# A change to a kernel

A Trainium2 kernel in raw Bass. Each change is traced through the code before it is run; then its result is given, and at the end why.

## The inputs

From the reference program:

~~~python
kernel_name = 'mk_gnn_resnorm_d2_gnn_r8_87a663'
~~~

The reference program's inputs, by name, type and shape:

~~~text
x: float32 [12500, 64]
src: int32 [200000]
dst: int32 [200000]
edge_attr_16: float32 [200000, 16]
L0_gnn_Wf1: float32 [128, 64]
L0_gnn_bf1: float32 [64]
L0_gnn_Ws1: float32 [128, 64]
L0_gnn_bs1: float32 [64]
L0_gnn_Wf2: float32 [128, 64]
L0_gnn_bf2: float32 [64]
L0_gnn_Ws2: float32 [128, 64]
L0_gnn_bs2: float32 [64]
L1_gnn_W0: float32 [64, 64]
L1_gnn_We0: float32 [16, 64]
L1_gnn_as0: float32 [1, 1, 64]
L1_gnn_ad0: float32 [1, 1, 64]
L1_gnn_ae0: float32 [1, 1, 64]
L1_gnn_b0: float32 [64]
L1_gnn_g0: float32 [64]
L1_gnn_beta0: float32 [64]
L1_gnn_W1: float32 [64, 64]
L1_gnn_We1: float32 [16, 64]
L1_gnn_as1: float32 [1, 1, 64]
L1_gnn_ad1: float32 [1, 1, 64]
L1_gnn_ae1: float32 [1, 1, 64]
L1_gnn_b1: float32 [64]
L1_gnn_gf: float32 [64]
L1_gnn_betaf: float32 [64]
~~~

## The kernel

This version passes the check below. Parts that the changes do not touch are left out, as marked.

~~~python
from contextlib import ExitStack
import concourse.bass as bass
from concourse import mybir
from concourse.alu_op_type import AluOpType as ALU
F32 = mybir.dt.float32
BF16 = mybir.dt.bfloat16
I32 = mybir.dt.int32
ACT = mybir.ActivationFunctionType
AX = mybir.AxisListType
ds = bass.ds
P = 128
N = 12500
E = 200000
C = 64
D = 16
NB = -(-N // P)
# ... lines 17 to 20 left out
STEPS = NBATCH * P
GROUP = 4
UNROLL = 4
OCT = 8
STORE_UNITS = 2
CHUNKS = ((0, 32), (32, 64), (64, 88), (88, NB))
ITER = GROUP * UNROLL
UNIT = 2 * GROUP
UNITS = STEPS // UNIT
BUNITS = P // UNIT
SETS = 2
CG_UNROLL = 4
# ... lines 33 to 35 left out
CH = NBATCH
# ... lines 37 to 39 left out
TW = C + 1
ACC_ROW, TAB_ROW, SPREAD_ROW, SPAN_ROW = 0, 32, 64, 96
HALF = P // 2
PARTS = 3
SLOT = 8
# ... lines 45 to 50 left out
def wait(eng, sem, value):
    if isinstance(value, int) and value <= 0:
        return
    eng.wait_ge(sem, value)
def flat(ap):
    return ap.rearrange("p o c -> p (o c)")
class Core:
    def __init__(self, nc, ctx):
# ... lines 59 to 67 left out
        self.big = sb("big", [P, BIG + NB * C])
        self.node_a = self.big[:, BIG:BIG + NB * C].rearrange("p (b c) -> p b c", c=C)
# ... lines 70 to 78 left out
        self.onehot = sb("onehot", [P, UNROLL, GROUP, P])
        self.onehot_t = sb("onehot_t", [P, 2, GROUP, P])
        self.msg = sb("msg", [P, UNROLL, GROUP, AW])
        self.work = sb("work", [P, 18 * P + 16])
# ... lines 83 to 94 left out
        self.wc = self.small[:, 0:8 * C].rearrange("p (l c) -> p l c", l=2)
        self.bias = sb("bias", [P, 2, 2 * C])
        self.gw = sb("gw", [P, 2, C + 2])
        self.gvec = sb("gvec", [P, 6, C])
        self.pairs = [ctx.enter_context(nc.psum_tensor(f"bank{2 * i}{2 * i + 1}", [P, 2, 512], F32)) for i in range(4)]
        self.psum = [self.pairs[i // 2][:, i % 2, :] for i in range(8)]
        self.zero_bf = sb("zero_bf", [1, P], BF16)
        self.edge_rows = [nc.dram_tensor(f"edge_rows{b}", (2 * P if b else P, RW), F32, kind="Internal").ap() for b in range(NBATCH)]
        self.q_table = nc.dram_tensor("q_table", (NB * P, 2 * C), F32, kind="Internal").ap()
# ... lines 104 to 110 left out
    def sem(self, name):
        handle = self.cur[0].enter_context(self.nc.semaphore(name))
        self.cur[1].append(handle)
        return handle
# ... lines 115 to 120 left out
class Chain:
    def __init__(self, eng, sem, base=0):
        self.eng, self.sem, self.base, self.n = eng, sem, base, 0
    def __call__(self, ins):
        self.n += 1
        ins.then_inc(self.sem, 1)
        self.eng.wait_ge(self.sem, self.base + self.n)
def load_nodes(eng, dst, x, sem):
    full = (NB - 1) * P
    eng.dma_start(dst[:, 0:NB - 1, :], x[0:full, :].rearrange("(b p) c -> p b c", p=P)).then_inc(sem, 16)
    eng.dma_start(dst[0:LAST, NB - 1, :], x[full:N, :]).then_inc(sem, 16)
def setup(k, a):
    nc = k.nc
    k.next_stage()
    s_const, s_pad, s_int = k.sem("set_const"), k.sem("set_pad"), k.sem("set_int")
    s_we, s_w, s_x, s_ea = k.sem("set_edge_weights"), k.sem("set_weights"), k.sem("set_x"), [k.sem("set_ea0"), k.sem("set_ea1")]
    s_rows, s_thr, s_cmp, s_cnt = k.sem("set_rows"), k.sem("set_thr"), k.sem("set_cmp"), k.sem("set_cnt")
    s_trow, s_tcol, s_tidx = k.sem("set_trow"), k.sem("set_tcol"), k.sem("set_tidx")
    s_part, s_blank_ea, s_store = k.sem("set_part"), k.sem("set_blank_ea"), [k.sem("set_store0"), k.sem("set_store1")]
    s_g, s_rel, s_tr, s_out = k.setup_rows, k.sem("set_rel"), k.sem("set_tr"), k.sem("set_out")
# ... lines 141 to 146 stand in the diff
    at += CH * P
    sint = k.big[:, at:at + CH * P].bitcast(I32).rearrange("p (c e) -> p c e", e=P)
    at += CH * P
    ea = [words.rearrange("p (c e d) -> p c e d", c=2, d=D) for words in (k.big[:, at:at + 2 * P * D], k.wide[:, 8000:8000 + 2 * P * D])]
    neigh = k.work[:, 0:2 * CH].bitcast(I32).rearrange("p (c w) -> p c w", w=2)
    blk = k.work[:, 32:32 + CH].bitcast(I32)
    thr = k.work[:, 48:48 + CH]
    tile1 = k.work[:, 64:64 + CH]
    step_col = k.work[:, 80:80 + CH]
    tcol = k.work[:, 96:96 + CH]
    tidx = k.work[:, 112:112 + CH].bitcast(I32)
    off = k.work[:, 128:128 + CH]
    first = k.work[:, 146:146 + CH]
    ones_bf = k.work[:, 144:145].bitcast(BF16)[:, 0:1]
    vb = k.work[:, 160:160 + 2 * D].rearrange("p (l d) -> p l d", d=D)
    wet = k.work[0:C, 192:192 + 2 * D].rearrange("p (l d) -> p l d", d=D)
    att = k.work[0:C, 224:230]
    aeb = k.work[0:C, 256:512].rearrange("p (l e) -> p l e", e=P)
    wt = k.work[0:C, 512:512 + 2 * C].rearrange("p (l c) -> p l c", c=C)
    we = k.work[0:D, 640:640 + 2 * C].rearrange("p (l c) -> p l c", c=C)
# ... lines 167 to 169 left out
    base = k.work[0:1, 1024:1024 + UNITS]
    cmp = [k.wide[:, 3 * STEPS + i * STEPS // 2:3 * STEPS + (i + 1) * STEPS // 2].bitcast(BF16) for i in range(2)]
    at = 4 * STEPS
    gath = [k.wide[:, at + i * RW:at + (i + 1) * RW] for i in range(2)]
    at += 2 * RW
    rel = [k.wide[:, at + i * P:at + (i + 1) * P] for i in range(2)]
    rel_bf = [k.onehot[:, 0, i, 0:P // 2].bitcast(BF16) for i in range(2)]
# ... lines 177 to 184 left out
    with nc.Block() as block:
        @block.gpsimd
        def _(pool):
# ... lines 188 to 201 left out
            nc.gpsimd.iota(first, pattern=[[P, CH]], base=-P, channel_multiplier=0, allow_small_or_imprecise_dtypes=True).then_inc(s_const, 1)
# ... lines 203 to 220 left out
        def _(sp):
# ... lines 222 to 236 left out
            load_nodes(sp, k.node_a, a["x"], s_x)
# ... lines 238 to 254 left out
            sp.wait_ge(s_x, 32)
# ... lines 256 to 259 left out
        def _(act):
            def load(duo):
                to, done = ea[duo % 2], s_ea[duo % 2]
                for c in range(2 * duo, min(2 * duo + 2, CH)):
                    t0 = c * P
                    if c < CH - 1:
                        act.dma_start(to[:, c % 2], a["edge_attr_16"][t0 * P:(t0 + P) * P, :].rearrange("(p e) d -> p e d", e=P)).then_inc(done, 16)
                    else:
                        act.dma_start(to[0:part, c % 2], a["edge_attr_16"][t0 * P:FULL * P, :].rearrange("(p e) d -> p e d", e=P)).then_inc(done, 16)
                        act.dma_start(to[part:part + 1, c % 2, 0:tail, :], a["edge_attr_16"][FULL * P:E, :].rearrange("(p e) d -> p e d", p=1)).then_inc(done, 16)
            def w(out, in_, done=s_w):
                act.dma_start(out, in_).then_inc(done, 16)
            act.wait_ge(s_pad, 5)
            for l, we_n in enumerate(("L1_gnn_We0", "L1_gnn_We1")):
                w(we[:, l, :], a[we_n], s_we)
                w(k.gw[0:C, l, 0:C], a[f"L1_gnn_W{l}"], s_we)
                for j, v in enumerate(("as", "ad", "ae")):
                    w(att[:, 3 * l + j:3 * l + j + 1], a[f"L1_gnn_{v}{l}"].rearrange("a h c -> c (a h)"), s_we)
            load(0)
            load(1)
            for l in range(2):
                for h, m in enumerate("fs"):
                    big = a[f"L0_gnn_W{m}{l + 1}"]
                    for half in (slice(0, C), slice(C, 2 * C)):
                        w(k.wc[half, l, h * C:(h + 1) * C], big[0:C, :])
                        w(k.wc[half, l, (2 + h) * C:(3 + h) * C], big[C:2 * C, :])
# ... lines 286 to 291 stand in the diff
                    if duo + 3 == DUOS:
                        act.wait_ge(s_blank_ea, 1)
                    load(duo + 2)
                for b in batches_after(duo):
                    act.wait_ge(s_tr, b + 1)
                    bank = k.psum[b % 2]
                    nc.scalar.activation(k.dst_rel[:, b * P:(b + 1) * P], bank[:, 0:P], ACT.Copy).then_inc(s_out, 1)
# ... lines 299 to 304 stand in the diff
            v.wait_ge(s_const, NCONST)
            nc.vector.tensor_copy(k.ident_bf[:, :], k.ident[:, :])
            v.wait_ge(s_we, 16 * 10)
            for l in range(2):
                link(nc.vector.tensor_copy(aeb[:, l, :], att[:, 3 * l + 2:3 * l + 3].broadcast_to([C, P])))
            v.wait_ge(s_wt, 1)
            nc.vector.tensor_copy(wet.rearrange("p l d -> p (l d)"), k.psum[7][0:C, 0:2 * D]).then_inc(s_wtc, 1)
            nc.vector.tensor_copy(wt.rearrange("p l c -> p (l c)"), k.psum[7][0:C, P:P + 2 * C]).then_inc(s_wtc, 1)
            v.wait_ge(s_wv, 1)
            link(nc.vector.tensor_copy(vb.rearrange("p l d -> p (l d)"), k.psum[6][:, 0:2 * D]))
            for l in range(2):
                link(nc.vector.tensor_copy(k.gw[0:C, l, C:C + 2], k.psum[6][0:C, P + 2 * l:P + 2 * l + 2]))
# ... lines 317 to 330 left out
            for j in range(4):
                link(nc.vector.tensor_copy(t_row[:, j * STEPS // 4:(j + 1) * STEPS // 4], k.psum[2 + j][0:1, 0:STEPS // 4]))
# ... lines 333 to 341 left out
            link(nc.vector.scalar_tensor_tensor(by_unit, by_unit, float(NB - 1), base.unsqueeze(2).broadcast_to([1, UNITS, UNIT]), ALU.min, ALU.subtract))
            link(nc.vector.tensor_scalar(k.offsets[SPAN_ROW:SPAN_ROW + 1, :], b_row, float(P), None, ALU.mult))
            v.wait_ge(s_tcol, 1)
            link(nc.vector.tensor_copy(tcol, k.psum[6][:, 256:256 + CH]))
            link(nc.vector.tensor_scalar(first, first, 0.0, None, ALU.max))
            nc.vector.tensor_tensor(tidx, tcol, first, ALU.subtract).then_inc(s_tidx, 1)
# ... lines 348 to 364 left out
            def keep_src(b):
                v.wait_ge(s_tr, b + 1)
                v.wait_ge(s_out, 3 * b + 3)
                nc.vector.tensor_copy(k.src_idx[:, b * P:(b + 1) * P], k.psum[b % 2][:, P:2 * P]).then_inc(s_src, 1)
# ... lines 369 to 383 left out
        def _(pe):
            pe.wait_ge(s_const, NCONST)
            pe.wait_ge(s_we, 16 * 10)
            for l in range(2):
                nc.tensor.transpose(k.psum[7][0:C, l * D:(l + 1) * D], we[:, l, :], k.ident[0:D, 0:D])
            for l in range(2):
                last = nc.tensor.transpose(k.psum[7][0:C, P + l * C:P + (l + 1) * C], k.gw[0:C, l, 0:C], k.ident[0:C, 0:C])
# ... lines 391 to 393 left out
            for l in range(2):
                nc.tensor.matmul(k.psum[6][:, l * D:(l + 1) * D], aeb[:, l, :], wet[:, l, :], start=True, stop=True)
            for l in range(2):
                last = nc.tensor.matmul(k.psum[6][0:C, P + 2 * l:P + 2 * l + 2], wt[:, l, :], att[:, 3 * l:3 * l + 2], start=True, stop=True)
            last.then_inc(s_wv, 1)
            for c in range(CH):
                pe.wait_ge(s_cmp, c + 1)
                for j in range(4):
                    w = STEPS // 4
                    last = nc.tensor.matmul(k.psum[2 + j][0:1, 0:w], ones_bf, cmp[c % 2][:, j * w:(j + 1) * w], start=c == 0, stop=c == CH - 1)
                last.then_inc(s_cnt, 1)
            pe.wait_ge(s_trow, 1)
            pe.wait_ge(s_ch, 5)
# ... lines 407 to 412 stand in the diff
                wait(pe, s_out, 3 * (b - 1))
                wait(pe, s_src, b - 1)
                g = gath[b % 2]
                for j, m in enumerate((rel[b % 2], g[:, SRC:SRC + P], g[:, AE:AE + P], g[:, AE + P:AE + 2 * P])):
                    last = nc.tensor.transpose(k.psum[b % 2][:, j * P:(j + 1) * P], m, k.ident[:, :])
                last.then_inc(s_tr, 1)
def table_units():
    return [(first, min(OCT, NB - first)) for first in range(0, NB, OCT)]
def turn_units(k, pe, units, s_t, s_tc):
    def turn(u):
        first, count = units[u]
        wait(pe, s_tc, u - 1)
        for j in range(count // 2):
            pair = k.node_a[:, first + 2 * j:first + 2 * j + 2, :].rearrange("p b c -> p (b c)")
# ... lines 427 to 492 stand in the diff
            stores = 0
# ... lines 494 to 500 stand in the diff
def build_onehot(nc, k, to, s):
    return nc.vector.tensor_tensor(to, k.iota[:, :].unsqueeze(1).broadcast_to([P, UNIT, P]),
                                   k.dst_rel[:, ds(s, UNIT)].unsqueeze(2).broadcast_to([P, UNIT, P]), ALU.is_equal)
def load_offsets(k, eng, row, first, count, top):
    _, values = k.nc.values_load_multi_w_load_instructions(
        k.offsets[row:row + 1, ds(first, count)], engines=[eng.engine], min_val=0, max_val=top,
        skip_runtime_bounds_check_because="setup takes the minimum with the last block's offset")
    return values
def open_span(nc, k, pair):
    for half in range(2):
        nc.tensor.matmul(pair[:, half, :].rearrange("p (i c) -> p i c", c=P)[:, :, 0:AW], k.zero_bf[:, :],
                         k.zero_bf[:, 0:AW].unsqueeze(1).broadcast_to([1, GROUP, AW]), start=True, stop=False)
def close_span(nc, k, pair):
    for half in range(2):
        last_one = nc.tensor.matmul(pair[:, half, 0:1], k.zero_bf[:, :], k.zero_bf[:, 0:1], start=False, stop=True)
    return last_one
def counts(eng, first, lo, hi):
    return {c: first + c if isinstance(first, int) else eng.snap(first + c) for c in range(lo, hi + 1)}
def rel_slots(words):
    return [words[:, q * UNIT * P:(q + 1) * UNIT * P].bitcast(BF16) for q in range(2)]
def rel_row(k, pair):
    return k.rel_rows.rearrange("(q s) e -> q (s e)", s=2 * UNIT)[ds(pair, 1), :].broadcast_to([P, 2 * UNIT * P])
# ... lines 523 to 531 left out
def stages(u, first, last, *lagged):
    for lag, stage in lagged:
        c = u - lag
        if not (first and c < 0) and not (last and c >= 0):
            stage(c)
def cg_edges(k, layer):
    nc = k.nc
    k.next_stage()
    n = f"cge{layer}_"
    (s_zero, s_S, s_T, s_X0, s_X, s_ln, s_softf, s_softs, s_sig, s_msg, s_agg, s_acc, s_idx, s_act) = (
        k.sem(n + x) for x in ("zero", "onehot", "onehot_t", "pre_half", "pre", "ln", "soft_f", "soft_s", "sig", "msg", "agg", "acc", "idx", "act"))
    s_row, row_base = k.rows, list(k.row_base)
# ... lines 544 to 550 stand in the diff
    at = CG_UNROLL * GROUP * P
    turned = by_set(k.wide[:, at:at + UNROLL * GROUP * P].rearrange("p (u i c) -> p u i c", u=UNROLL, c=P))
    soft = by_set(k.work[:, 0:UNROLL * GROUP * P].rearrange("p (u i c) -> p u i c", u=UNROLL, c=2 * C))
    onehot, msg = by_set(k.onehot), by_set(k.msg)
    pre = [k.pairs[j][:, :, :].rearrange("p u (i c) -> p (u i) c", c=2 * C) for j in range(SETS)]
# ... lines 556 to 561 stand in the diff
            k.clear_old(sp)
            def fetch(it):
                for q in range(2):
                    wait(sp, s_T, (it - 1) * CG_UNROLL + 2 * q + 2 if not isinstance(it, int) or it else 0)
                    sp.sem_inc(s_turn, 1)
                    sp.dma_start(rel[q], rel_row(k, it * 2 + q)).then_inc(s_rel[q], 16)
            fetch(0)
            with sp.Fori(1, CG_ITERS) as it:
                fetch(it)
        @block.gpsimd
        def _(pool):
            def batch(b):
                for s in range(P):
# ... lines 575 to 585 left out
                    pool.indirect_dma_start(out=ring[:, group % UNROLL, s % GROUP, :], out_offset=None, in_=k.q_table,
                                            in_offset=bass.IndirectOffsetOnAxis(ap=k.idx_stage[:, s:s + 1], axis=0)).then_inc(s_row[group % UNROLL], 16)
            nc.gpsimd.tensor_copy(k.idx_stage[:, 0:HALF], k.src_idx[:, 0:HALF]).then_inc(s_idx, 1)
            batch(0)
            with pool.Fori(1, NBATCH) as b:
                batch(b)
        @block.vector
        def _(v):
# ... lines 594 to 599 stand in the diff
                    start, = load_offsets(k, v, ACC_ROW, it * (CG_UNROLL * UNIT) + c * UNIT, 1, (NB - UNIT) * AW)
                    wait(v, s_agg, n[c + 1])
                    wait(v, s_acc, n[c + 1])
                    to = acc[:, ds(start, UNIT * AW)].rearrange("p (i c) -> p i c", c=AW)[:, :, 0:width]
                    nc.vector.tensor_tensor(to, to, agg[c % SETS].rearrange("p (i c) -> p i c", c=P)[:, :, 0:width], ALU.add).then_inc(s_acc, 1)
                def spread(c):
                    wait(v, s_agg, n[c - 1])
                    build_onehot(nc, k, onehot[c % SETS], it * (CG_UNROLL * UNIT) + c * UNIT).then_inc(s_S, 1)
                def onehot_t(c):
                    v.wait_ge(s_rel[c // 2], it * 16 + 16)
                    wait(v, s_X, n[c - 1])
                    nc.vector.tensor_scalar(turned[c % SETS].rearrange("p i c -> p (i c)"), rel_unit(rel[c // 2], c % 2), k.iota_col[:, :], None, ALU.is_equal).then_inc(s_T, 1)
# ... lines 612 to 616 left out
                def message(c):
                    j = c % SETS
                    wait(v, s_sig, n[c + 1])
                    wait(v, s_softs, n[c + 1])
                    nc.vector.tensor_tensor(msg[j][:, :, 0:C], soft[j][:, :, f_half], soft[j][:, :, s_half], ALU.mult).then_inc(s_msg, 1)
                for u in range(CG_UNROLL):
                    stages(u, first, last, (3, add), (1, spread), (0, onehot_t), (1, softs), (1, message))
            pipelined(v, CG_ITERS, iteration)
# ... lines 625 to 630 stand in the diff
                    j = c % SETS
                    wait(act, s_X, n[c + 1])
                    wait(act, s_msg, n[c - 1])
                    nc.scalar.activation(soft[j], pre[j], ACT.Abs).then_inc(s_act, 1)
                    act.wait_ge(s_act, 1)
                    nc.scalar.activation(soft[j], soft[j], ACT.Exp, scale=-1.0).then_inc(s_act, 1)
                    act.wait_ge(s_act, 2)
                    act.sem_clear(s_act)
                    nc.scalar.activation(soft[j], soft[j], ACT.Ln, bias=1.0).then_inc(s_ln, 1)
                    if layer == 0:
                        wait(act, s_agg, n[c - 1])
                        nc.scalar.activation(msg[j][:, :, C:C + 2], k.ae[:, ds(it * (CG_UNROLL * UNIT) + c * UNIT, UNIT), :], ACT.Copy)
# ... lines 643 to 648 left out
        def _(pe):
            def iteration(it, first, last):
# ... lines 651 to 653 left out
                def form(c, half):
                    j, u = c % SETS, 2 * (c % SETS) + half
                    if half == 0:
                        blocks[c] = load_offsets(k, pe, TAB_ROW, it * (CG_UNROLL * UNIT) + c * UNIT, UNIT, (NB - 1) * 2 * C)
                    pe.wait_ge(s_row[u], gathered + (16 * GROUP * (c // SETS + 1) + row_base[u]))
                    if half == 0:
                        wait(pe, s_softs, n[c - 1])
                    nc.tensor.matmul(k.psum[u][:, :], k.ident[:, :], ring[:, u].rearrange("p i c -> p (i c)"), start=True, stop=False)
                    if half == 0:
                        wait(pe, s_T, n[c + 1])
                    for i in range(GROUP):
                        last_one = nc.tensor.matmul(k.psum[u][:, i * P:(i + 1) * P], turned[j][:, half * GROUP + i, :],
                                                    p_tab[:, ds(blocks[c][half * GROUP + i], 2 * C)], start=False, stop=i == GROUP - 1)
                    last_one.then_inc((s_X0, s_X)[half], 1)
                def segment_sum(c, half):
                    j = c % SETS
                    if half == 0:
# ... lines 671 to 674 left out
                    slots = load_offsets(k, pe, SPAN_ROW, it * (CG_UNROLL * UNIT) + c * UNIT + half * GROUP, GROUP, (UNIT - 1) * P)
                    for i in range(GROUP):
                        s = half * GROUP + i
                        nc.tensor.matmul(agg[j][:, ds(slots[i], width)], onehot[j][:, s, :],
                                                    msg[j][:, s, 0:width], start=False, stop=False)
                    if half:
                        close_span(nc, k, k.pairs[SETS + j]).then_inc(s_agg, 1)
# ... lines 682 to 687 stand in the diff
class LayerNorm:
    def __init__(self, k, n, sq):
        self.k, self.sq = k, sq
        self.s_ch, self.s_cent, self.s_sq, self.s_var, self.s_std, self.s_done = (
            k.sem(f"{n}ln_{x}") for x in ("chain", "centred", "squared", "var", "std", "done"))
        self.mean, self.var = k.node_col[:, 0, :], k.node_col[:, 1, :]
    def vector(self, v, prepare):
# ... lines 695 to 698 left out
        def wide(vec, i):
            b0, b1 = CHUNKS[i]
            return vec[:, b0:b1].unsqueeze(2).broadcast_to([P, b1 - b0, C])
# ... lines 702 to 740 left out
def cg_finish(k, layer, x):
    nc = k.nc
    k.next_stage()
    n = f"cgf{layer}_"
    s_blank, s_x, s_sum, s_pos = (k.sem(n + c) for c in ("blank", "x", "sum", "positive"))
    a = k.node_a
    x_again = k.big[:, 0:NB * C].rearrange("p (b c) -> p b c", c=C)
    norm = LayerNorm(k, n, k.node_b) if layer else None
    with nc.Block() as block:
        @block.vector
        def _(v):
# ... lines 752 to 754 left out
            if layer == 0:
# ... lines 756 to 762 left out
            def residual(i):
                b0, b1 = CHUNKS[i]
                if i == 0:
                    v.wait_ge(s_x, 32)
# ... lines 767 to 771 left out
        def _(act):
            if layer == 0:
                for i, (b0, b1) in enumerate(CHUNKS):
# ... lines 775 to 779 left out
        def _(sp):
            k.clear_old(sp)
            if layer == 1:
                sp.wait_ge(s_blank, 1)
                load_nodes(sp, x_again, x, s_x)
                for i, (b0, b1) in enumerate(CHUNKS):
                    sp.wait_ge(norm.s_done, i + 1)
                    sp.dma_start(k.x1_dram.rearrange("(b p) c -> p b c", p=P)[:, b0:b1, :], a[:, b0:b1, :]).then_inc(k.x1_kept, 16)
def gat_tables(k, layer):
    nc = k.nc
    k.next_stage()
    n = f"gat{layer}_t_"
    s_t, s_tc, s_m, s_even, s_odd, s_keep, s_st, s_ch = (
        k.sem(n + x) for x in ("turned", "turned_sb", "m", "even", "odd", "kept", "store", "chain"))
    stage = k.big[:, 0:NB * (C + 2)].rearrange("p (b c) -> p b c", c=C + 2)
    rows = k.xl_table.rearrange("(b p) c -> p b c", p=P)
    a_src, tmp, mean = (k.node_col[:, i, :] for i in (0, 2, 3))
    xt = k.work[:, 0:2 * OCT * C].rearrange("p (u j e) -> p u j e", u=2, e=P)
    units = table_units()
    last = len(units) - 1
    parts = [(lo, min(lo + STORE_UNITS, len(units))) for lo in range(0, len(units), STORE_UNITS)]
    def blocks(lo, hi):
        return units[lo][0], units[hi - 1][0] + units[hi - 1][1]
    def banks(u):
        at = 2 + u % 3 * 2
        return k.psum[at:at + 2]
    def rows_of(u, odd):
        first, count = units[u]
        return (stage[:, first + odd:first + count:2, :],
                banks(u)[odd][:, 0:count * C].rearrange("p (b c) -> p b c", c=P)[:, :, 0:C + 2])
    with nc.Block() as block:
        @block.tensor
        def _(pe):
            turn = turn_units(k, pe, units, s_t, s_tc)
            turn(0)
            for u, (first, count) in enumerate(units):
                if u < last:
                    turn(u + 1)
                pe.wait_ge(s_tc, u + 1)
                wait(pe, s_even, u - 2)
                wait(pe, s_odd, u - 2)
                for i in range(count):
                    half = slice(i % 2 * C, i % 2 * C + C)
                    last_one = nc.tensor.matmul(banks(u)[i % 2][:, i // 2 * P:i // 2 * P + C + 2], xt[half, u % 2, i // 2, :],
                                                k.gw[half, layer, :], start=True, stop=True)
                    if i >= count - 2:
                        last_one.then_inc(s_m, 1)
        @block.scalar
        def _(act):
            def keep(u):
                count = units[u][1]
                act.wait_ge(s_t, u + 1)
                wait(act, s_m, 2 * (u - 1))
                nc.scalar.activation(xt[:, u % 2, 0:count // 2, :], k.psum[u % 2][:, 0:count * C].rearrange("p (j e) -> p j e", e=P),
                                     ACT.Copy).then_inc(s_tc, 1)
            keep(0)
            for u in range(len(units)):
                if u < last:
                    keep(u + 1)
                act.wait_ge(s_m, 2 * u + 2)
                nc.scalar.activation(*rows_of(u, 0), ACT.Copy).then_inc(s_even, 1)
        @block.vector
        def _(v):
# ... lines 843 to 845 left out
            link(nc.vector.tensor_tensor(mean, k.loop_sum[:, :, layer], tmp, ALU.mult))
            for lo, hi in parts:
                for u in range(lo, hi):
                    v.wait_ge(s_m, 2 * u + 2)
                    nc.vector.tensor_copy(*rows_of(u, 1)).then_inc(s_odd, 1)
                b0, b1 = blocks(lo, hi)
                v.wait_ge(s_odd, hi)
                v.wait_ge(s_even, hi)
# ... lines 854 to 864 left out
        def _(sp):
            k.clear_old(sp)
            for lo, hi in parts:
                b0, b1 = blocks(lo, hi)
                sp.wait_ge(s_even, hi)
                sp.wait_ge(s_odd, hi)
                sp.dma_start(rows[:, b0:b1, :], stage[:, b0:b1, 0:TW]).then_inc(s_st, 16)
            sp.wait_ge(s_st, 16 * len(parts))
            if layer == 0:
                sp.wait_ge(k.x1_kept, 16 * len(CHUNKS))
def gat_edges(k, layer):
    nc = k.nc
    k.next_stage()
    n = f"gat{layer}_e_"
    (s_zero, a_T, a_X, s_sc, s_x3, s_x3c, s_cc, s_cr, s_tu, s_tub, s_dif, s_exp, s_w, s_wt, s_wsw,
     s_fb, s_fv, s_fe, s_done, e_S, e_m, e_w, e_agg, e_acc, s_ch, s_idx) = (
        k.sem(n + x) for x in (
# ... lines 882 to 884 left out
    s_near = k.sem(n + "near_sb")
# ... lines 886 to 888 left out
    s_turn = k.sem(n + "turn")
    s_rel = [k.sem(f"{n}rel{q}") for q in range(2)]
# ... lines 891 to 900 left out
    far = w[:, 13 * P:14 * P]
# ... lines 902 to 907 left out
    at = 2 * P * TW
# ... lines 909 to 914 left out
    turned = by_set(k.big[:, at:at + UNROLL * GROUP * P // 2].bitcast(BF16).rearrange("p (u i c) -> p u i c", u=UNROLL, c=P))
    onehot, msg = by_set(k.onehot), by_set(k.msg)
# ... lines 917 to 920 left out
    near = k.pairs[0][:, :, :].rearrange("p u c -> p (u c)")
# ... lines 922 to 943 left out
    with nc.Block() as block:
# ... lines 945 to 956 left out
        def _(pool):
            def batch(b, p, turn):
                for s in range(P):
                    half = s // HALF
# ... lines 961 to 966 left out
                    if s == HALF // 2:
                        if p == 1 or not isinstance(b, int) or b:
                            pool.wait_ge(s_gat[1 - p][1], turn * (16 * HALF) + (p * 16 * HALF + gat_base[1 - p][1]))
                            pool.sem_inc(s_turn, 1)
                        nc.gpsimd.tensor_copy(k.idx_stage[:, HALF:P], k.src_idx[:, ds(b * P + HALF, HALF)]).then_inc(s_idx, 1)
                    if s == HALF + HALF // 2:
                        pool.wait_ge(s_gat[p][0], turn * (16 * HALF) + (16 * HALF + gat_base[p][0]))
                        pool.sem_inc(s_turn, 1)
                        nc.gpsimd.tensor_copy(k.idx_stage[:, 0:HALF], k.src_idx[:, ds(b * P + P, HALF)]).then_inc(s_idx, 1)
                    if s % HALF == 0:
                        pool.wait_ge(s_idx, b * 2 + half + 1)
                        pool.sem_inc(s_turn, 1)
                    pool.indirect_dma_start(out=buf[p][:, s, :], out_offset=None, in_=k.xl_table,
                                            in_offset=bass.IndirectOffsetOnAxis(ap=k.idx_stage[:, s:s + 1], axis=0)).then_inc(s_gat[p][half], 16)
# ... lines 981 to 988 left out
        def _(v):
# ... lines 990 to 993 left out
            def turn_onehot(c, slot, pair, n):
                v.wait_ge(s_rel[slot], pair * 16 + 16)
                wait(v, a_X, n[c - 1])
                nc.vector.tensor_scalar(turned[c].rearrange("p i c -> p (i c)"), rel_unit(rel[slot], c), k.iota_col[:, :], None, ALU.is_equal).then_inc(a_T, 1)
# ... lines 998 to 1010 left out
            def scores(b, p, turn, link):
# ... lines 1012 to 1025 left out
                for half in range(2):
                    v.wait_ge(s_gat[p][half], turn * (16 * HALF) + (16 * HALF + gat_base[p][half]))
# ... lines 1028 to 1033 left out
                nc.vector.tensor_tensor(x3, x3, vneg.unsqueeze(1).broadcast_to([P, 3, P]), ALU.add).then_inc(s_sc, 1)
# ... lines 1035 to 1061 left out
            def factors(b, link):
                v.wait_ge(s_exp, b + 1)
                nc.vector.tensor_tensor(wx[:, 1, :], wx[:, 1, :], neq[:, 1:P + 1], ALU.mult).then_inc(s_w, 1)
                v.wait_ge(s_fv, b + 1)
                nc.vector.tensor_scalar(fac, k.iota_col[:, :], k.psum[5][:, 9:10], k.psum[5][:, 8:9], ALU.is_equal, ALU.mult).then_inc(s_fe, 1)
# ... lines 1067 to 1072 left out
            def batch(b, p, turn):
# ... lines 1074 to 1076 left out
                def sums(it, first, last):
# ... lines 1078 to 1086 left out
                    def message(c):
                        s = it * ITER + c * UNIT
                        wait(v, e_agg, n[c - 1])
                        nc.vector.tensor_tensor(msg[c % SETS][:, :, 0:C], gather[:, s:s + UNIT, 0:C],
                                                wsw[p][:, s:s + UNIT, 0:1].broadcast_to([P, UNIT, C]), ALU.mult).then_inc(e_m, 1)
                    def spread(c):
                        build_onehot(nc, k, onehot[c % SETS], step + c * UNIT).then_inc(e_S, 1)
# ... lines 1094 to 1122 left out
        def _(act):
            act.preload_act_table_set("natural_log_exp_and_others")
            def scores_t(b):
                act.wait_ge(s_x3, b + 1)
                nc.scalar.activation(x3t, k.psum[4][:, 0:3 * P].rearrange("p (j e) -> p j e", e=P), ACT.Copy).then_inc(s_x3c, 1)
# ... lines 1128 to 1133 left out
            def weights(b, p):
                act.wait_ge(s_wt, b + 1)
                wait(act, e_m, (b - 1) * BUNITS)
                nc.scalar.activation(wsw[p].rearrange("p s j -> p j s"), k.psum[4][:, 0:2 * P].rearrange("p (j s) -> p j s", s=P), ACT.Copy).then_inc(s_wsw, 1)
            def batch(b, p, turn):
                first_unit = b * BUNITS
                def sums(it):
                    n = counts(act, first_unit + it * GAT_UNROLL, -1, 0)
                    def weigh(c):
                        s = it * ITER + c * UNIT
                        wait(act, e_agg, n[c - 1])
                        nc.scalar.activation(msg[c % SETS][:, :, C:C + 2], wsw[p][:, s:s + UNIT, :], ACT.Copy).then_inc(e_w, 1)
# ... lines 1146 to 1163 left out
        def _(pe):
            def expand(it, step, column, c):
                at = load_offsets(k, pe, SPREAD_ROW, step + c * UNIT, UNIT, (NB - 1) * 2 * PARTS)
                pe.wait_ge(a_T, it * GAT_UNROLL + c + 1)
                for i in range(UNIT):
                    last_one = nc.tensor.matmul(near[:, ds(column + (c * UNIT + i) * SLOT, 2 * PARTS)], turned[c % SETS][:, i, :],
                                                spread_bf[:, ds(at[i], 2 * PARTS)], start=True, stop=True)
                last_one.then_inc(a_X, 1)
            with pe.Fori(0, BIT) as it:
                column = pe.snap(it * (ITER * SLOT))
                for c in range(GAT_UNROLL):
                    expand(it, it * ITER, column, c)
            def scores_t(b):
                pe.wait_ge(s_sc, b + 1)
                for j in range(3):
                    last = nc.tensor.transpose(k.psum[4][:, j * P:(j + 1) * P], x3[:, j, :], k.ident[:, :])
                last.then_inc(s_x3, 1)
            def ends_t(b):
                pe.wait_ge(s_cc, 2 * b + 2)
                for j in range(4):
                    last = nc.tensor.transpose(k.psum[5][0:1, j * P:(j + 1) * P], cols[:, j:j + 1], k.ident[:, :])
                last.then_inc(s_cr, 1)
            def carries_t(b):
                pe.wait_ge(s_tu, 2 * b + 2)
                nc.tensor.matmul(k.psum[5][:, 0:1], t_row[:, 0:P], k.ones_row[:, 0:1], start=True, stop=True)
                nc.tensor.matmul(k.psum[5][:, 1:2], u_row[:, 1:P + 1], k.ones_row[:, 0:1], start=True, stop=True).then_inc(s_tub, 1)
            def factor_all(b):
                pe.wait_ge(s_fb, 2 * b + 2)
                nc.tensor.matmul(k.psum[5][:, 8:10], k.ones_row[:, :], fpair, start=True, stop=True).then_inc(s_fv, 1)
            def weights_t(b):
                pe.wait_ge(s_w, b + 1)
                for j in range(2):
                    last = nc.tensor.transpose(k.psum[4][:, j * P:(j + 1) * P], wx[:, j, :], k.ident[:, :])
                last.then_inc(s_wt, 1)
            def batch(b, p, turn):
                first_unit = b * BUNITS
                def sums(it, first, last):
                    n = counts(pe, first_unit + it * GAT_UNROLL, -1, 1)
                    step = (b * BIT + it) * ITER
                    def segment_sum(c):
# ... lines 1204 to 1210 left out
                        for i in range(UNIT):
                            nc.tensor.matmul(sums_of[j][:, ds(slots[i], C + 2)], onehot[j][:, i, :],
                                                        msg[j][:, i, 0:C + 2], start=False, stop=False)
                        close_span(nc, k, sum_pair[j]).then_inc(e_agg, 1)
                    for u in range(GAT_UNROLL):
                        if not begins(b):
                            stages(u, first, last, (1, segment_sum))
                        if spreads(b):
                            stages(u, first, last, (1, lambda c: expand((b + 2) * BIT + it, (b * BIT + it) * ITER + 2 * P, it * ITER * SLOT, c)))
# ... lines 1220 to 1235 left out
def gat_finish(k, layer, out):
    nc = k.nc
    k.next_stage()
    n = f"gat{layer}_f_"
    s_ch, s_fill, s_sum, s_cent, s_sq, s_sqsum, s_var, s_std, s_y, s_x, s_xb, s_res, s_st = (
        k.sem(n + x) for x in ("chain", "fill", "colsum", "centred", "squared", "sqsum", "var", "std", "scaled", "x1", "x1_beta", "residual", "store"))
    sq = k.big[:, 0:NB * C].rearrange("p (b c) -> p b c", c=C)
    selfw, den = k.node_col[:, 0, :], k.node_col[:, 1, :]
    total = k.work[:, 0:C]
    shift = k.work[:, C:2 * C]
    std = k.work[:, 2 * C:3 * C]
    bias, gamma, beta = (k.gvec[:, 3 * layer + j, :] for j in range(3))
    a = k.node_a
    norm = LayerNorm(k, n, sq) if layer else None
    last = len(CHUNKS) - 1
    def over_nodes(vec, i):
        return vec.unsqueeze(1).broadcast_to([P, CHUNKS[i][1] - CHUNKS[i][0], C])
    def over_chan(vec, i):
        b0, b1 = CHUNKS[i]
        return vec[:, b0:b1].unsqueeze(2).broadcast_to([P, b1 - b0, C])
# ... lines 1256 to 1259 left out
    with nc.Block() as block:
        @block.vector
        def _(v):
            link = Chain(v, s_ch)
            def signal(ins, i, sem):
                if i < last:
                    ins.then_inc(sem, 1)
                    return
                link(ins)
                nc.vector.tensor_scalar(a[:, NB - 1, :], a[:, NB - 1, :], k.row_mask[:, :], None, ALU.mult).then_inc(sem, 1)
# ... lines 1270 to 1278 left out
            link(nc.vector.tensor_reduce(total, by_block(k.psum[0]), AX.X, ALU.add))
            link(nc.vector.scalar_tensor_tensor(shift, total, 1.0 / N, bias, ALU.mult, ALU.add))
            link(nc.vector.tensor_tensor(shift, bias, shift, ALU.subtract))
# ... lines 1282 to 1284 left out
            link(nc.vector.tensor_reduce(total, by_block(k.psum[1]), AX.X, ALU.add))
# ... lines 1286 to 1289 left out
            if layer == 0:
# ... lines 1291 to 1301 left out
        def _(pe):
            def column_sums(bank, t, ready):
                for i, (b0, b1) in enumerate(CHUNKS):
                    pe.wait_ge(ready, i + 1)
                    units = [(u, min(u + OCT, b1)) for u in range(b0, b1, OCT)]
                    for u0, u1 in reversed(units):
# ... lines 1308 to 1310 left out
            column_sums(k.psum[0], a, s_fill).then_inc(s_sum, 1)
            column_sums(k.psum[1], sq, s_sq).then_inc(s_sqsum, 1)
        @block.scalar
        def _(act):
# ... lines 1315 to 1319 left out
            if layer == 0:
# ... lines 1321 to 1325 left out
        if layer == 1:
            @block.gpsimd
            def _(pool):
                pool.wait_ge(s_x, 16)
                nc.gpsimd.tensor_tensor(k.node_b, k.node_b, beta.unsqueeze(1).broadcast_to([P, NB, C]), ALU.add).then_inc(s_xb, 1)
        @block.sync
        def _(sp):
            k.clear_old(sp)
            if layer == 1:
                sp.wait_ge(s_fill, len(CHUNKS))
                sp.dma_start(k.node_b, k.x1_dram.rearrange("(b p) c -> p b c", p=P)).then_inc(s_x, 16)
                full = (NB - 1) * P
                rows = out[0:full, :].rearrange("(b p) c -> p b c", p=P)
                for i, (b0, b1) in enumerate(CHUNKS):
                    b1 = min(b1, NB - 1)
                    sp.wait_ge(norm.s_done, i + 1)
                    sp.dma_start(rows[:, b0:b1, :], k.node_a[:, b0:b1, :]).then_inc(s_st, 16)
                sp.dma_start(out[full:N, :], k.node_a[0:LAST, NB - 1, :]).then_inc(s_st, 16)
                sp.wait_ge(s_st, 16 * (len(CHUNKS) + 1))
def gnn_resnorm_kernel(nc, a, out, upto=99):
    ctx = ExitStack()
    with ctx:
# ... lines 1348 to 1354 stand in the diff
            gat_tables(k, layer)
            gat_edges(k, layer)
            gat_finish(k, layer, out)
        k.close()
_INS = ["x", "src", "dst", "edge_attr_16",
        "L0_gnn_Wf1", "L0_gnn_bf1", "L0_gnn_Ws1", "L0_gnn_bs1", "L0_gnn_Wf2", "L0_gnn_bf2", "L0_gnn_Ws2", "L0_gnn_bs2",
        "L1_gnn_W0", "L1_gnn_We0", "L1_gnn_as0", "L1_gnn_ad0", "L1_gnn_ae0", "L1_gnn_b0", "L1_gnn_g0", "L1_gnn_beta0",
# ... lines 1362 to 1376 left out
~~~

## The check

Each version is built for the chip and then run in the instruction-level simulator with its race detector on. The run must end, and the outputs must be finite and agree with the reference within bounds. A version can fail by a data race, a semaphore race, a deadlock, NaN or inf, wrong values, a read of memory that it has not written, or a refusal by the build. The simulator fills memory that was never written with NaN and refuses most reads of bytes that still belong to an earlier tile.

## Change 1, to the kernel above

~~~diff
--- before.py
+++ after.py
@@ -141,6 +141,14 @@
     s_wt, s_wtc, s_wv, s_wvc = k.sem("set_wt"), k.sem("set_wtc"), k.sem("set_wv"), k.sem("set_wvc")
     s_ch, s_gw, s_src = k.sem("set_chain"), k.sem("set_gw"), k.sem("set_src")
     s_rb, s_kept = k.sem("set_rel_bf"), [k.sem("set_kept0"), k.sem("set_kept1")]
+    s_t, s_tc, s_mq, s_q = (k.sem("set_q_" + x) for x in ("turned", "turned_sb", "far", "copied"))
+    s_qst = [k.sem(f"set_q_store{i}") for i in range(3)]
+    units = table_units()
+    xt = k.work[:, 1240:1240 + 2 * OCT * C].rearrange("p (u j e) -> p u j e", u=2, e=P)
+    q_stage = [words.rearrange("p (b c) -> p b c", c=2 * C) for words in (
+        k.onehot_t[:, :, :, :].rearrange("p u i c -> p (u i c)"), k.onehot[:, 1:3].rearrange("p u i c -> p (u i c)"),
+        k.msg[:, :, :, :].rearrange("p u i c -> p (u i c)")[:, 0:OCT * 2 * C])]
+    q_rows = k.q_table.rearrange("(b p) c -> p b c", p=P)
     rows = k.big[:, 0:CH * RW].rearrange("p (c w) -> p c w", w=RW)
     at = CH * RW
     dint = k.big[:, at:at + CH * P].bitcast(I32).rearrange("p (c e) -> p c e", e=P)
@@ -286,6 +294,23 @@
                     w(k.bias[:, l, h * C:(h + 1) * C], a[f"L0_gnn_b{m}{l + 1}"].rearrange("(p c) -> p c", p=1).broadcast_to([P, C]))
             for j, v in enumerate(("b0", "g0", "beta0", "b1", "gf", "betaf")):
                 w(k.gvec[:, j, :], a["L1_gnn_" + v].rearrange("(p c) -> p c", p=1).broadcast_to([P, C]))
+            def keep(u):
+                count = units[u][1]
+                act.wait_ge(s_t, u + 1)
+                wait(act, s_mq, 2 * (u - 1))
+                nc.scalar.activation(xt[:, u % 2, 0:count // 2, :], k.psum[u % 2][:, 0:count * C].rearrange("p (j e) -> p j e", e=P),
+                                     ACT.Copy).then_inc(s_tc, 1)
+            keep(0)
+            for u, (first, count) in enumerate(units):
+                if u + 1 < len(units):
+                    keep(u + 1)
+                act.wait_ge(s_mq, 2 * u + 2)
+                wait(act, s_qst[u % 3], 16 * (u // 3))
+                for odd in range(2):
+                    nc.scalar.activation(q_stage[u % 3][:, odd:count:2, :],
+                                         k.psum[2 + u % 2 * 2 + odd][:, 0:count * C].rearrange("p (b c) -> p b c", c=2 * C), ACT.Copy).then_inc(s_q, 1)
+                act.wait_ge(s_q, 2 * u + 2)
+                act.dma_start(q_rows[:, first:first + count, :], q_stage[u % 3][:, 0:count, :]).then_inc(s_qst[u % 3], 16)
             for duo in range(DUOS + 1):
                 if duo + 2 < DUOS:
                     act.wait_ge(s_part, TERMS * (duo + 1))
@@ -299,6 +324,8 @@
                     for l in range(2):
                         nc.scalar.activation(k.ae[:, b * P:(b + 1) * P, l], bank[:, (2 + l) * P:(3 + l) * P], ACT.Copy).then_inc(s_out, 1)
             act.wait_ge(s_w, 16 * (20 + 6))
+            for i in range(3):
+                act.wait_ge(s_qst[i], 16 * ((len(units) + 2 - i) // 3))
         @block.vector
         def _(v):
             link = Chain(v, s_ch)
@@ -407,6 +434,16 @@
             for b in range(NBATCH):
                 last = nc.tensor.transpose(k.psum[6][:, 256 + b:257 + b], t_row[:, b * P:(b + 1) * P], k.ident[0:1, 0:1])
             last.then_inc(s_tcol, 1)
+            pe.wait_ge(s_x, 32)
+            pe.wait_ge(s_w, 16 * (20 + 6))
+            turn = turn_units(k, pe, units, s_t, s_tc)
+            turn(0)
+            for u in range(len(units)):
+                if u + 1 < len(units):
+                    turn(u + 1)
+                pe.wait_ge(s_tc, u + 1)
+                wait(pe, s_q, 2 * (u - 1))
+                table_products(k, 0, units[u][1], k.psum[2 + u % 2 * 2:4 + u % 2 * 2], xt[:, u % 2], 2 * C, s_mq)
             for b in range(NBATCH):
                 pe.wait_ge(s_g[b % 2], 16 * (b // 2 + 1))
                 pe.wait_ge(s_rel, 2 * b + 2)
@@ -427,66 +464,61 @@
             last_one = k.nc.tensor.transpose(k.psum[u % 2][:, j * P:(j + 1) * P], pair, k.ident[:, :])
         last_one.then_inc(s_t, 1)
     return turn
+def table_products(k, layer, count, banks, xt, column, done):
+    for i in range(count):
+        j, odd = i // 2, i % 2
+        half = slice(odd * C, odd * C + C)
+        last_one = k.nc.tensor.matmul(banks[odd][:, j * 2 * C:(j + 1) * 2 * C], xt[half, j, :],
+                                      k.wc[half, layer, column:column + 2 * C], start=True, stop=True)
+        if i >= count - 2:
+            last_one.then_inc(done, 1)
 def cg_tables(k, layer):
     nc = k.nc
     k.next_stage()
     n = f"cgt{layer}_"
-    s_t, s_tc, s_mq, s_mp, s_p, s_q, s_st = (k.sem(n + x) for x in ("turned", "turned_sb", "far", "near", "p", "q", "store"))
-    p_tab = k.big[:, 0:NB * 2 * C].rearrange("p (b c) -> p b c", c=2 * C)
+    s_t, s_tc, s_mq, s_even, s_odd, s_st = (k.sem(n + x) for x in ("turned", "turned_sb", "far", "even", "odd", "store"))
     q_stage = k.wide[:, 0:NB * 2 * C].rearrange("p (b c) -> p b c", c=2 * C)
     q_rows = k.q_table.rearrange("(b p) c -> p b c", p=P)
     xt = k.work[:, 0:2 * OCT * C].rearrange("p (u j e) -> p u j e", u=2, e=P)
     units = table_units()
     last = len(units) - 1
-    def banks(u, near):
-        at = 2 + (2 * u + near) % 3 * 2
+    def banks(u):
+        at = 2 + u % 3 * 2
         return k.psum[at:at + 2]
+    def rows_of(u, odd):
+        first, count = units[u]
+        return (q_stage[:, first + odd:first + count:2, :], banks(u)[odd][:, 0:count * C].rearrange("p (b c) -> p b c", c=2 * C))
     with nc.Block() as block:
         @block.tensor
         def _(pe):
             turn = turn_units(k, pe, units, s_t, s_tc)
-            def multiply(u, near, done):
-                for i in range(units[u][1]):
-                    j, odd = i // 2, i % 2
-                    half = slice(odd * C, odd * C + C)
-                    column = 0 if near else 2 * C
-                    last_one = nc.tensor.matmul(banks(u, near)[odd][:, j * 2 * C:(j + 1) * 2 * C], xt[half, u % 2, j, :],
-                                                k.wc[half, layer, column:column + 2 * C], start=True, stop=True)
-                    if i >= units[u][1] - 2:
-                        last_one.then_inc(done, 1)
             turn(0)
             for u in range(len(units)):
                 if u < last:
                     turn(u + 1)
                 pe.wait_ge(s_tc, u + 1)
-                wait(pe, s_p, 2 * (u - 1))
-                multiply(u, 0, s_mq)
-                wait(pe, s_q, 2 * u)
-                multiply(u, 1, s_mp)
+                wait(pe, s_even, u - 2)
+                wait(pe, s_odd, u - 2)
+                table_products(k, layer, units[u][1], banks(u), xt[:, u % 2], 2 * C, s_mq)
         @block.scalar
         def _(act):
             def keep(u):
                 count = units[u][1]
                 act.wait_ge(s_t, u + 1)
-                wait(act, s_mp, 2 * (u - 1))
+                wait(act, s_mq, 2 * (u - 1))
                 nc.scalar.activation(xt[:, u % 2, 0:count // 2, :], k.psum[u % 2][:, 0:count * C].rearrange("p (j e) -> p j e", e=P),
                                      ACT.Copy).then_inc(s_tc, 1)
             keep(0)
-            for u, (first, count) in enumerate(units):
+            for u in range(len(units)):
                 if u < last:
                     keep(u + 1)
                 act.wait_ge(s_mq, 2 * u + 2)
-                for odd in range(2):
-                    nc.scalar.activation(q_stage[:, first + odd:first + count:2, :],
-                                         banks(u, 0)[odd][:, 0:count * C].rearrange("p (b c) -> p b c", c=2 * C), ACT.Copy).then_inc(s_q, 1)
+                nc.scalar.activation(*rows_of(u, 0), ACT.Copy).then_inc(s_even, 1)
         @block.vector
         def _(v):
-            for u, (first, count) in enumerate(units):
-                v.wait_ge(s_mp, 2 * u + 2)
-                for odd in range(2):
-                    nc.vector.tensor_tensor(p_tab[:, first + odd:first + count:2, :],
-                                            banks(u, 1)[odd][:, 0:count * C].rearrange("p (b c) -> p b c", c=2 * C),
-                                            k.bias[:, layer, :].unsqueeze(1).broadcast_to([P, count // 2, 2 * C]), ALU.add).then_inc(s_p, 1)
+            for u in range(len(units)):
+                v.wait_ge(s_mq, 2 * u + 2)
+                nc.vector.tensor_copy(*rows_of(u, 1)).then_inc(s_odd, 1)
         @block.sync
         def _(sp):
             k.clear_old(sp)
@@ -494,7 +526,8 @@
             for lo in range(0, len(units), STORE_UNITS):
                 hi = min(lo + STORE_UNITS, len(units))
                 b0, b1 = units[lo][0], units[hi - 1][0] + units[hi - 1][1]
-                sp.wait_ge(s_q, 2 * hi)
+                sp.wait_ge(s_even, hi)
+                sp.wait_ge(s_odd, hi)
                 sp.dma_start(q_rows[:, b0:b1, :], q_stage[:, b0:b1, :]).then_inc(s_st, 16)
                 stores += 1
             sp.wait_ge(s_st, 16 * stores)
@@ -544,7 +577,11 @@
     k.row_base = [r + UNITS // SETS * GROUP * 16 for r in row_base]
     s_turn = k.sem(n + "turn")
     s_rel = [k.sem(f"{n}rel{q}") for q in range(2)]
+    s_t, s_tc, s_mp, s_p = (k.sem(n + x) for x in ("turned", "turned_sb", "near", "p"))
+    units = table_units()
     p_tab = k.big[:, 0:NB * 2 * C]
+    p_blocks = p_tab.rearrange("p (b c) -> p b c", c=2 * C)
+    xt = k.work[:, 0:2 * OCT * C].rearrange("p (u j e) -> p u j e", u=2, e=P)
     ring = k.big[:, NB * 2 * C:NB * 2 * C + RING].rearrange("p (u i c) -> p u i c", u=UNROLL, c=2 * C)
     acc = k.wide[:, NB * C:NB * (C + AW)]
     rel = rel_slots(k.wide[:, 0:CG_UNROLL * GROUP * P])
@@ -556,6 +593,9 @@
     agg = [k.pairs[SETS + j][:, :, :].rearrange("p u c -> p (u c)") for j in range(SETS)]
     width = AW if layer == 0 else C
     f_half, s_half = slice(0, C), slice(C, 2 * C)
+    def banks(u):
+        at = 2 + u % 3 * 2
+        return k.psum[at:at + 2]
     with nc.Block() as block:
         @block.sync
         def _(sp):
@@ -594,6 +634,12 @@
             nc.vector.memset(k.acc, 0.0).then_inc(s_acc, 1)
             if layer == 0:
                 nc.vector.memset(k.msg[:, :, :, C + 2:C + 3], 1.0).then_inc(s_zero, 1)
+            for u, (first, count) in enumerate(units):
+                v.wait_ge(s_mp, 2 * u + 2)
+                for odd in range(2):
+                    nc.vector.tensor_tensor(p_blocks[:, first + odd:first + count:2, :],
+                                            banks(u)[odd][:, 0:count * C].rearrange("p (b c) -> p b c", c=2 * C),
+                                            k.bias[:, layer, :].unsqueeze(1).broadcast_to([P, count // 2, 2 * C]), ALU.add).then_inc(s_p, 1)
             def iteration(it, first, last):
                 n = counts(v, it * CG_UNROLL, -3, 3)
                 def add(c):
@@ -625,6 +671,11 @@
         @block.scalar
         def _(act):
             act.preload_act_table_set("natural_log_exp_and_others")
+            for u, (first, count) in enumerate(units):
+                act.wait_ge(s_t, u + 1)
+                wait(act, s_mp, 2 * (u - 1))
+                nc.scalar.activation(xt[:, u % 2, 0:count // 2, :], k.psum[u % 2][:, 0:count * C].rearrange("p (j e) -> p j e", e=P),
+                                     ACT.Copy).then_inc(s_tc, 1)
             def iteration(it):
                 n = counts(act, it * CG_UNROLL, -1, 4)
                 for c in range(CG_UNROLL):
@@ -682,6 +733,15 @@
                 for u in range(CG_UNROLL):
                     stages(u, first, last, (0, lambda c: form(c, 0)), (2, lambda c: segment_sum(c, 1)),
                            (0, lambda c: form(c, 1)), (1, lambda c: segment_sum(c, 0)))
+            turn = turn_units(k, pe, units, s_t, s_tc)
+            turn(0)
+            for u in range(len(units)):
+                if u + 1 < len(units):
+                    turn(u + 1)
+                pe.wait_ge(s_tc, u + 1)
+                wait(pe, s_p, 2 * (u - 2))
+                table_products(k, layer, units[u][1], banks(u), xt[:, u % 2], 0, s_mp)
+            pe.wait_ge(s_p, 2 * len(units))
             if layer == 0:
                 pe.wait_ge(s_zero, 1)
             pipelined(pe, CG_ITERS, iteration)
@@ -1348,7 +1408,8 @@
         k = Core(nc, ctx)
         setup(k, a)
         for layer in range(2):
-            cg_tables(k, layer)
+            if layer:
+                cg_tables(k, layer)
             cg_edges(k, layer)
             cg_finish(k, layer, a["x"])
         for layer in range(2):
~~~

### Trace

1. Hunks, in order.
 - Setup names: `s_t, s_tc, s_mq, s_q`, three `s_qst`, `xt = k.work[:, 1240:2264]`, three `q_stage` buffers (`onehot_t`, `onehot[:, 1:3]`, `msg`), `q_rows`.
 - Setup scalar queue: `keep`, evacuation of banks 2-5, stores to `q_table`; at its end, waits on `s_qst`.
 - Setup tensor queue: turns into banks 0-1 and products into banks 2-5, placed before the batch transposes.
 - `table_products` is factored out. `cg_tables` loses its near half and now uses `s_even`/`s_odd`; its sync wait changes to match.
 - `cg_edges`: new `s_t, s_tc, s_mp, s_p`, `p_blocks`, `xt` in `work[0:1024]`, `banks`; new prologues on vector, scalar and tensor.
 - The driver skips `cg_tables` for layer 0.

2. Sizes. NB = 98, so `table_units()` gives 13 units: twelve of count 8 and a last of count 2. A unit of q is 8*128 = 1024 words. `onehot_t` holds 2*4*128 = 1024, and `onehot[:, 1:3]` also 1024. `msg` is 16*AW; column C+2 = 66 is written in it, so AW is at least 67 and 16*67 = 1072 covers 1024. `work` has 18*128+16 = 2320 columns and xt ends at 2264. Batches of 128 steps of 128 edges make 13 batches, so STEPS = 1664, UNITS = 208, and `base` ends at 1024+208 = 1232, below 1240. `rel_bf` lives in `onehot[:, 0, ...]`, outside slots 1 and 2. No overlap among printed tiles; lines 167-169 and 177-184 are left out.

3. Does the setup tensor queue have its inputs? `node_a` comes from `load_nodes(sp, k.node_a, a["x"], s_x)`, two DMAs, and `pe.wait_ge(s_x, 32)` needs both in full. Rows 84-127 of block 97 are not loaded; the old layer-0 `cg_tables` turned the same blocks straight after setup, so setup writes them. The line that does so, and its order against the load, is left out. For `k.wc`, the `s_w` count is 2*2*2*2 = 16 weight loads, 4 biases and 6 vectors: 26. The wait is `16 * (20 + 6)`, so every load has landed and no intermediate count is relied on.

4. Are banks 2-5 free when the first products are written? They held the counts, which vector copies by `link(nc.vector.tensor_copy(t_row[...], k.psum[2 + j]...))`. The PE transposes of `t_row` come before the new code and stand behind `pe.wait_ge(s_trow, 1)`; for them to be right, `s_trow` must follow all four copies. Bank 6 is still being read for `tcol`, but the new code writes banks 0-5 only. Banks 0 and 1 have no earlier printed use in setup. No bank conflict appears.

5. Setup pipeline by hand.
 - PE: turn(0) to bank 0 (s_t 1), turn(1) to bank 1 (s_t 2), wait s_tc 1, products 0 into banks 2 and 3 (s_mq 2).
 - u=1: turn(2) waits s_tc 1, meaning bank 0 was copied; wait s_tc 2; products 1 into banks 4 and 5.
 - u=2: turn(3) waits s_tc 2; wait s_tc 3; wait s_q 2, so unit 0 has left banks 2 and 3.
 - Scalar: keep(0), keep(1), wait s_mq 2, evacuate unit 0 (s_q 2), store; keep(2) waits s_mq 2, so xt slot 0 is free.
 - Middle, u=6: PE waits s_q 10 = units 0-4, and bank pair 2,3 was last used by unit 4. Scalar supplies it after s_mq 10, which PE gave at u=4.
 - Last, u=12: count 2, so `i >= 0` increments twice and s_mq reaches 26. Scalar waits 2*12+2 = 26.
 No cycle arises within the pipeline.

6. Are the stage buffers safe to reuse? Unit 3 waits `s_qst[0]` at 16, the full store of unit 0; unit 12 waits 64, four stores. Each semaphore has one store in flight, so no partial count of a later DMA can fill in. The Trainium skill (DMA) says only the full 16 means all data landed. The source is guarded too: `act.wait_ge(s_q, 2 * u + 2)` stands before `act.dma_start`. Final waits: (13+2-i)//3 gives 5, 4, 4, matching units 0,3,6,9,12; 1,4,7,10; 2,5,8,11. The table is complete in DRAM before `cg_edges` gathers.

7. Can the new place in the scalar queue deadlock? Scalar now holds back `load(duo + 2)` until all 13 units are done, and those need PE past `s_cmp`, `s_trow` and `s_tcol`. If vector had to finish the edge parts of duo 2 before making `t_row`, a cycle would close. In printed order, vector does the `t_row` copies, `tcol` and `tidx`, and only then defines `keep_src`. The parts and their placement (among 317-330, 348-364 and 369-383) and pool's (203-220) are left out. `load(0)` and `load(1)` still precede the table, so two duos can be consumed. No printed line shows the cycle, though this cannot be fully closed.

8. After the table, batch 0 transposes into bank 0 with no wait on `s_out`. The last scalar reads of banks 0 and 1 are keep(12) and keep(11), and `pe.wait_ge(s_tc, 13)` at u=12 closes that. `s_tr`, `s_out` and `s_src` keep their values.

9. Name capture: setup's tile `first` is read by vector, while scalar's loop variable `first` is local to scalar's function. `at` is not used by the new xt. In `cg_edges`, `iteration(it, first, last)` shadows by parameter. `s_t` and `s_T` differ, and semaphores "turn" and "turned" have different names.

10. `cg_edges` prologue. `banks(u)` cycles through 2-3, 4-5, 6-7. At u=3 PE waits s_p 2 (unit 0 read); at u=12, s_p 20 = units 0-9, and pair 2-3 was last used by unit 9. Scalar's copy u waits s_t u+1 and s_mp 2(u-1): u=2 needs products 0, which PE issues before turn(2). Vector waits 2u+2, at most 26. PE ends with `pe.wait_ge(s_p, 26)`, so `p_tab` is whole before `form` reads it, and banks 2-7 are drained before `form` and the spans write them. Banks 0 and 1 are closed by s_tc 13.

11. Does xt in `work[0:1024]` collide with `soft` in the same place? Scalar writes `soft` after `wait(act, s_X, n[c + 1])`; `s_X` comes from PE matmuls after all products, and matmuls complete in order. `rel` and `turned` are in `wide[0:4096]`, `acc` starts at 6272, and the ring starts after `p_tab` in `big` at 12544. `node_a` sits beyond BIG. None overlap. The `s_acc` and `s_zero` counts are unchanged by the prologue.

12. `table_products` puts even blocks (partitions 0-63) in the first bank and odd ones (64-127) in the second. Two row tiles thus never share a bank, the case in which the Trainium skill (PSUM) warns of collisions. A 128-wide fp32 slice at j*128 fits a bank for j up to 3. Columns 2C give q and column 0 gives p, as the removed `multiply` did.

13. `cg_tables` for layer 1: three pairs with waits `s_even, u-2` and `s_odd, u-2`. At u=3 both need unit 0. Sync waits both at `hi` before storing. Its removed `p_tab` work is now in `cg_edges`, which runs for both layers. With layer 0 skipped, `k.clear_old(sp)` in `cg_edges` clears setup's semaphores instead; every new one is awaited to its last value inside setup (s_t 13, s_tc 13, s_mq 26, s_q 26, s_qst 80/64/64).

14. Weighing: the riskiest access is the write of banks 2-5 in setup over the counts, closed by the `s_trow` wait. What stays open is the unseen order of edge parts against `t_row` (step 7) and unseen tiles in setup. No fault is found in the printed lines, so the forecast is a pass, with a deadlock in setup as the leading alternative.

Verdict before the run: it passes the check (chance of passing: 79 in 100).

### Result

The version passed the check. It also gave the right result on a Trainium2 chip.

## Why change 1 passed

A near version failed with a semaphore race:

~~~text
SemaphoreRace: Activation (I-312) waits for semaphore $143 set_q_store >= 16, which can be met by Activation (I-290) (incremented it to 16) and also by Activation (I-306) (incremented it to 48): on hardware the wait may pass after either.
~~~

From that version to this one:

~~~diff
--- before.py
+++ after.py
@@ -142,5 +142,6 @@
     s_ch, s_gw, s_src = k.sem("set_chain"), k.sem("set_gw"), k.sem("set_src")
     s_rb, s_kept = k.sem("set_rel_bf"), [k.sem("set_kept0"), k.sem("set_kept1")]
-    s_t, s_tc, s_mq, s_q, s_st = (k.sem("set_q_" + x) for x in ("turned", "turned_sb", "far", "copied", "store"))
+    s_t, s_tc, s_mq, s_q = (k.sem("set_q_" + x) for x in ("turned", "turned_sb", "far", "copied"))
+    s_qst = [k.sem(f"set_q_store{i}") for i in range(3)]
     units = table_units()
     xt = k.work[:, 1240:1240 + 2 * OCT * C].rearrange("p (u j e) -> p u j e", u=2, e=P)
@@ -305,10 +306,10 @@
                     keep(u + 1)
                 act.wait_ge(s_mq, 2 * u + 2)
-                wait(act, s_st, 16 * (u - 2))
+                wait(act, s_qst[u % 3], 16 * (u // 3))
                 for odd in range(2):
                     nc.scalar.activation(q_stage[u % 3][:, odd:count:2, :],
                                          k.psum[2 + u % 2 * 2 + odd][:, 0:count * C].rearrange("p (b c) -> p b c", c=2 * C), ACT.Copy).then_inc(s_q, 1)
                 act.wait_ge(s_q, 2 * u + 2)
-                act.dma_start(q_rows[:, first:first + count, :], q_stage[u % 3][:, 0:count, :]).then_inc(s_st, 16)
+                act.dma_start(q_rows[:, first:first + count, :], q_stage[u % 3][:, 0:count, :]).then_inc(s_qst[u % 3], 16)
             for duo in range(DUOS + 1):
                 if duo + 2 < DUOS:
@@ -324,5 +325,6 @@
                         nc.scalar.activation(k.ae[:, b * P:(b + 1) * P, l], bank[:, (2 + l) * P:(3 + l) * P], ACT.Copy).then_inc(s_out, 1)
             act.wait_ge(s_w, 16 * (20 + 6))
-            act.wait_ge(s_st, 16 * len(units))
+            for i in range(3):
+                act.wait_ge(s_qst[i], 16 * ((len(units) + 2 - i) // 3))
         @block.vector
         def _(v):
~~~

The easiest place to break was reuse of the three `q_stage` buffers. Scalar fills `q_stage[u % 3]` while earlier stores may still be reading the other two. `wait(act, s_qst[u % 3], 16 * (u // 3))` keeps this right. Unit 3 waits for 16 on `s_qst[0]`, which only the store of unit 0 can have raised by then. The next store on that semaphore is issued after this wait, so each semaphore has at most one store in flight.

The near version counted all stores on one `s_st` and waited `16 * (u - 2)`. At unit 3 that is 16, with the stores of units 0, 1 and 2 possibly in flight. The message shows I-312 waiting for `set_q_store >= 16`, met by I-290 (to 16) or I-306 (to 48). These are likely the stores of units 0 and 2. If a later store supplied the count, the buffer of unit 0 could be overwritten while still being read.

The rule is in the message, and the Trainium skill's DMA page agrees: DMAs sharing a semaphore can fill a count before the earlier one has landed, so the page asks for one semaphore per in-flight slot. Whether the near version corrupts data on the chip was not run.

The trace in hindsight. The forecast was right. Step 6 decided it: it saw one store in flight per `s_qst` semaphore, which is exactly what the near version lacked. The last step nevertheless ranked the write of banks 2-5 as the riskiest access. Recounted: unit 12 waits 64, the final waits are 80, 64 and 64, and the `s_w` loads number 26.

Steps 2, 3, 4, 7 and 13 leaned on left-out lines: unseen tiles, the tail rows of block 97, what `s_trow` follows, the order of edge parts against `t_row`, and what `clear_old` clears. The pass settles the deadlock doubt of step 7. The correct run on a chip supports the rest, without showing which unseen line does it.

To carry over. When stores rotate over several buffers, check that each increment which the wait for a buffer does not count is ordered after that wait or after the increments it counts; a partial shared count over stores in flight together does not identify which one finished.
